# A change to a kernel

A Trainium2 kernel in raw Bass. Each change is traced through the code before it is run; then its result is given, and at the end why.

## The inputs

From the reference program:

~~~python
kernel_name = 'mk_dlrm_tower_d1_rec_r8_fe93c4'
~~~

The reference program's inputs, by name, type and shape:

~~~text
dense_ctx: float32 [2048, 16]
ids: int32 [2048, 27]
tbl_0: float32 [1000, 128]
tbl_1: float32 [1250, 128]
tbl_2: float32 [1000, 128]
tbl_3: float32 [1000, 128]
tbl_4: float32 [12500, 128]
tbl_5: float32 [1250, 128]
tbl_6: float32 [1000, 128]
tbl_7: float32 [1000, 128]
tbl_8: float32 [12500, 128]
tbl_9: float32 [125000, 128]
tbl_10: float32 [12500, 128]
tbl_11: float32 [1000, 128]
tbl_12: float32 [1000, 128]
tbl_13: float32 [12500, 128]
tbl_14: float32 [12500, 128]
tbl_15: float32 [12500, 128]
tbl_16: float32 [1250, 128]
tbl_17: float32 [12500, 128]
tbl_18: float32 [1000, 128]
tbl_19: float32 [12500, 128]
tbl_20: float32 [1000, 128]
tbl_21: float32 [1000, 128]
tbl_22: float32 [1000, 128]
tbl_23: float32 [1000, 128]
tbl_24: float32 [12500, 128]
tbl_25: float32 [1000, 128]
tbl_26: float32 [1000, 128]
W_top1: float32 [367, 512]
b_top1: float32 [512]
W_top2: float32 [512, 256]
b_top2: float32 [256]
W_top3: float32 [256, 1]
~~~

## The kernel

This version passes the check below.

~~~python
from contextlib import ExitStack
import numpy as np
import concourse.bass as bass
from concourse import mybir
F32 = mybir.dt.float32
F32R = mybir.dt.float32r
I32 = mybir.dt.int32
ALU = mybir.AluOpType
ACT = mybir.ActivationFunctionType
B = 2048
F = 27
D = 128
CTX = 16
H1, H2 = 512, 256
P = 128
MT = 256
NM = B // MT
HALF = MT // P
FS = 32
J = 4
GROUPS = -(-F // J)
ONE_HOT = (11, 12, 20, 21, 22, 23, 25, 26)
ROWS = 1000
TP = 125
TC = ROWS // TP
CG = 4
GT = TC // CG
GATHER = tuple(f for f in range(F) if f not in ONE_HOT)
COLUMNS = GATHER + ONE_HOT
NX = len(ONE_HOT)
OH_SLOTS = 4
STAGES = 3
def pairs(features):
    return [features[i:i + 2] for i in range(0, len(features), 2)]
OH_UNITS = pairs(ONE_HOT)
QUADS = [GATHER[i:i + 4] for i in range(0, len(GATHER), 4)]
GA_UNITS = [(q, h) for h in range(HALF) for q in QUADS]
NI = len(OH_UNITS)
NJ = len(GA_UNITS)
PARTS = (range(0, len(QUADS)), range(len(QUADS), NJ))
OG_AT = [GT * sum(len(u) for u in OH_UNITS[:n]) for n in range(NI + 1)]
NOG = OG_AT[NI]
assert NOG % OH_SLOTS == 0
NL = 7
NB = 8
BS = MT // NB
ZP = 4
NG = BS // 4
ORDER = [("ids", 1), ("split", 0), ("hot", 0), ("row", 0), ("ids", 2), ("row", 1), ("hot", 1), ("layer", 0),
         ("row", 2), ("layer", 1), ("ids", 3), ("hot", 2), ("row", 3), ("layer", 2), ("layer", 3),
         ("row", 4), ("hot", 3), ("ids", NI), ("layer", 4), ("layer", 5),
         ("row", 5), ("layer", 6), ("gram", 0), ("row", 6), ("gram", 1), ("row", 7), ("gram", 2), ("row", 8), ("row", 9),
         ("gram", 3), ("gram", 4), ("gram", 5), ("gram", 6), ("gram", 7)]
UNITS = [w for w in ORDER if w[0] in ("hot", "row")]
SPLIT_W1 = {3: 0, 4: 1, 5: 2, 6: 3}
NU = len(UNITS)
assert NU == NI + NJ and NU % 2 == 0
FIRST_HALF = 1 + max(v for v, (kind, n) in enumerate(UNITS) if kind == "hot" or n in PARTS[0])
def cover():
    at = [[q] for q in range(4)]
    for r in range(1, GROUPS):
        for q in range(4):
            at[q].append((r + 3) % GROUPS if q == (r - 1) % 4 else at[q][-1])
    return at
def layers_of(at):
    ends = [r for r in range(GROUPS) if r == GROUPS - 1 or at[r] != at[r + 1]]
    return [(min((r + 1) * J, F), at[r]) for r in reversed(ends)]
assert GROUPS == 7
COVER = cover()
PAINT = [layers_of(COVER[q]) for q in range(4)]
LAYERS = max(len(layers) for layers in PAINT)
ACT_SAMPLES = [(0, 1) for b in range(NB)]
DVE_SAMPLES = [tuple(s for s in range(4) if s not in ACT_SAMPLES[b]) for b in range(NB)]
def copies(samples, b, t=0):
    return LAYERS * sum(len(s) for s in samples) * t + LAYERS * sum(len(s) for s in samples[:b])
def known(t):
    return isinstance(t, int)
def build(nc, ids, ids_t, ctx_t, tables, w1z, b1, w2, b2, w3, out):
    ctx = ExitStack()
    with ctx:
        def sb(name, shape, dt=F32):
            return ctx.enter_context(nc.sbuf_tensor(name, shape, dt))
        def sem(name):
            return ctx.enter_context(nc.semaphore(name))
        ident = sb("ident", [P, P])
        row_of = sb("row_of", [P, TC])
        sel = sb("sel", [NX, NX, P], F32R)
        ids_rows = [sb(f"ids_rows{i}", [P, HALF, F], I32) for i in range(2)]
        ids_f = sb("ids_f", [NX, B], F32R)
        stage = sb("stage", [P, STAGES * TC * D])
        tab_hi = sb("tab_hi", [P, NX, TC, D], F32R)
        tab_lo = sb("tab_lo", [P, NX, TC, D], F32R)
        one_hot = sb("one_hot", [P, OH_SLOTS, CG, MT], F32R)
        rows = sb("rows", [P, NJ, 4, D])
        x = sb("x", [P, MT, FS])
        z = sb("z", [P, J, MT])
        z_hi = sb("z_hi", [P, J, MT], F32R)
        z_lo = sb("z_lo", [P, J, MT], F32R)
        w1_hi = sb("w1_hi", [P, J, H1], F32R)
        w1_lo = sb("w1_lo", [P, J, H1], F32R)
        w2_sb = sb("w2_sb", [P, H1 // P, H2])
        w3_sb = sb("w3_sb", [P, H2 // P])
        b1_sb = sb("b1_sb", [P, H1 // P])
        b2_sb = sb("b2_sb", [P, H2 // P])
        h1 = stage[:, 0:H1 // P * MT].rearrange("p (k b) -> p k b", b=MT)
        h2 = stage[:, H1 // P * MT:(H1 + H2) // P * MT].rearrange("p (k b) -> p k b", b=MT)
        y = sb("y", [P, B // P])
        y_rows = sb("y_rows", [B // P, P])
        ids_ps = ctx.enter_context(nc.psum_tensor("ids_ps", [P, 2, 512], F32))
        x_ps = ctx.enter_context(nc.psum_tensor("x_ps", [P, 2, 512], F32))
        g_ps = ctx.enter_context(nc.psum_tensor("g_ps", [P, 4, 512], F32))
        ids_loaded = [sem(f"ids_loaded{i}") for i in range(2)]
        idsr_loaded = sem("idsr_loaded")
        tab_loaded = [sem(f"tab_loaded{i}") for i in range(STAGES)]
        tab_hi_done = sem("tab_hi_done")
        tab_lo_done = sem("tab_lo_done")
        w1_loaded = sem("w1_loaded")
        w1_hi_done = sem("w1_hi_done")
        w1_lo_done = sem("w1_lo_done")
        w_loaded = sem("w_loaded")
        ident_zero = sem("ident_zero")
        ident_done = sem("ident_done")
        row_done = sem("row_done")
        const_done = sem("const_done")
        pads_done = sem("pads_done")
        ids_bcast = sem("ids_bcast")
        oh_ready = sem("oh_ready")
        oh_used = sem("oh_used")
        gathered = [sem(f"gathered{j}") for j in range(NJ)]
        transposed = sem("transposed")
        x_out = sem("x_out")
        gram_ready = sem("gram_ready")
        z_act = sem("z_act")
        z_dve = sem("z_dve")
        z_hi_done = sem("z_hi_done")
        z_lo_done = sem("z_lo_done")
        ctx_loaded = sem("ctx_loaded")
        l_ready = sem("l_ready")
        l_out = sem("l_out")
        y_turned = sem("y_turned")
        y_copied = sem("y_copied")
        y_stored = sem("y_stored")
        stage_ids = rows[0:NX, NJ - 4:NJ, :, :].rearrange("p j i d -> p (j i d)").bitcast(I32)
        assert 4 * 4 * D == B
        stage_tab = [stage[0:TP, i * TC * D:(i + 1) * TC * D] for i in range(STAGES)]
        stage_w1 = stage[:, 0:J * H1]
        def flat(table):
            return table.rearrange("p c d -> p (c d)")
        def row_slots(j):
            features, h = GA_UNITS[j]
            return [(i, f, h) for i, f in enumerate(features)]
        def macro_tiles(engine, body):
            body(0, True, False)
            with engine.Fori(1, NM - 1) as t:
                body(t, False, False)
            body(NM - 1, False, True)
        def copy_blocks(engine, copy, t, b, samples, signal):
            src = g_ps[:, 2 * (b % 2):2 * (b % 2) + 2, 0:4 * 4 * F].rearrange("p a (g s m) -> p a g s m", g=4, s=4)
            dst = z[:, :, b * BS:(b + 1) * BS].rearrange("p j (a g s) -> p a g s j", g=4, s=4)
            for n, (k, s) in enumerate((k, s) for k in range(LAYERS) for s in samples[b]):
                if k:
                    engine.wait_ge(signal, copies(samples, b, t) + n - len(samples[b]) + 1)
                for q in range(4):
                    if k < len(PAINT[q]):
                        nr, group = PAINT[q][k]
                        c, nj = group * J, min(J, F - group * J)
                        last = copy(dst[32 * q:32 * q + nr, :, :, s, 0:nj], src[32 * s:32 * s + nr, :, :, s, c:c + nj])
                last.then_inc(signal, 1)
        block = ctx.enter_context(nc.Block())
        @block.sync
        def _(sp):
            def load_ids(t, part):
                sp.dma_start(ids_rows[part][:, :, :],
                             ids.rearrange("(c p) f -> p c f", p=P)[:, bass.ds(t * HALF, HALF), :]).then_inc(ids_loaded[part], 16)
            for part in range(2):
                load_ids(0, part)
            for i, f in enumerate(ONE_HOT):
                sp.dma_start(stage_ids[i:i + 1, :], ids_t[f:f + 1, :]).then_inc(idsr_loaded, 16)
            for i in range(NX):
                if i >= STAGES:
                    sp.wait_ge(tab_lo_done, i - STAGES + 1)
                sp.dma_start(stage_tab[i % STAGES],
                             tables[ONE_HOT[i]].rearrange("(p c) d -> p (c d)", c=TC)).then_inc(tab_loaded[i % STAGES], 16)
            sp.dma_start(w2_sb[:, :, :], w2.rearrange("(k p) n -> p k n", p=P)).then_inc(w_loaded, 16)
            with nc.allow_non_contiguous_dma(reason="biases and the last layer's weights, once"):
                sp.dma_start(w3_sb[:, :], w3.rearrange("(k p) n -> p (k n)", p=P)).then_inc(w_loaded, 16)
                sp.dma_start(b1_sb[:, :], b1.rearrange("(k p) -> p k", p=P)).then_inc(w_loaded, 16)
                sp.dma_start(b2_sb[:, :], b2.rearrange("(k p) -> p k", p=P)).then_inc(w_loaded, 16)
            sp.wait_ge(tab_lo_done, NX)
            sp.dma_start(stage_w1, w1z.rearrange("p j k -> p (j k)")).then_inc(w1_loaded, 16)
            def load_context(t):
                for q in range(4):
                    sp.dma_start(z[32 * q + F:32 * q + F + CTX // 4, 0, :],
                                 ctx_t[q * CTX // 4:(q + 1) * CTX // 4, bass.ds(t * MT, MT)]).then_inc(ctx_loaded, 16)
            def body(t, first, last):
                if first:
                    sp.wait_ge(pads_done, 1)
                else:
                    sp.wait_ge(z_lo_done, ZP * t)
                    sp.nop(nofuse=True)
                load_context(t)
                if last:
                    return
                for part, units in enumerate(PARTS):
                    for j in units:
                        sp.wait_ge(gathered[j], 16 * len(row_slots(j)) * (t + 1))
                        sp.nop(nofuse=True)
                    load_ids(t + 1, part)
            macro_tiles(sp, body)
        @block.gpsimd
        def _(pool):
            pool.memset(ident[:, :], 0.0).then_inc(ident_zero, 1)
            pool.wait_ge(ident_zero, 1)
            pool.affine_select(out=ident[:, :], in_=ident[:, :], compare_op=ALU.not_equal, fill=1.0,
                               base=0, pattern=[[-1, P]], channel_multiplier=1).then_inc(ident_done, 1)
            pool.iota(row_of[:, :], pattern=[[1, TC]], base=0, channel_multiplier=TC,
                      allow_small_or_imprecise_dtypes=True).then_inc(row_done, 1)
            def body(t, first, last):
                for j in range(NJ):
                    if first and j == NJ - 4:
                        pool.wait_ge(const_done, 2)
                    part = int(j in PARTS[1])
                    if j in (PARTS[0][0], PARTS[1][0]):
                        pool.wait_ge(ids_loaded[part], 16 * t + 16)
                        pool.nop(nofuse=True)
                    if not first:
                        pool.wait_ge(transposed, NJ * (t - 1) + j + 1)
                        pool.nop(nofuse=True)
                    for i, f, h in row_slots(j):
                        pool.indirect_dma_start(
                            out=rows[:, j, i, :], out_offset=None, in_=tables[f][:, :],
                            in_offset=bass.IndirectOffsetOnAxis(ap=ids_rows[part][:, h, f:f + 1], axis=0),
                        ).then_inc(gathered[j], 16)
            macro_tiles(pool, body)
        @block.vector
        def _(dve):
            dve.wait_ge(ident_done, 1)
            dve.tensor_copy(sel[:, :, :], ident[0:NX, 0:NX].unsqueeze(2).to_broadcast([NX, NX, P])).then_inc(const_done, 1)
            dve.wait_ge(idsr_loaded, 16 * NX)
            dve.tensor_copy(ids_f[:, :], stage_ids).then_inc(const_done, 1)
            dve.wait_ge(row_done, 1)
            def split_tables(u):
                for i in range(2 * u, 2 * u + 2):
                    dve.wait_ge(tab_hi_done, i + 1)
                    dve.tensor_tensor(flat(tab_lo[0:TP, i, :, :]), stage_tab[i % STAGES],
                                      flat(tab_hi[0:TP, i, :, :]).bitcast(F32), ALU.subtract).then_inc(tab_lo_done, 1)
            def make_one_hots(t, u, groups):
                for n in groups:
                    at = OG_AT[u] + n
                    dve.wait_ge(ids_bcast, NI * t + u + 1)
                    if not (known(t) and t == 0 and at < OH_SLOTS):
                        dve.wait_ge(oh_used, NOG * t + at - OH_SLOTS + 1)
                    i, c = n // GT, n % GT * CG
                    dve.tensor_tensor(one_hot[0:TP, at % OH_SLOTS, :, :],
                                      ids_ps[0:TP, u % 2, i * MT:(i + 1) * MT].unsqueeze(1).to_broadcast([TP, CG, MT]),
                                      row_of[0:TP, c:c + CG].unsqueeze(2).to_broadcast([TP, CG, MT]),
                                      ALU.is_equal).then_inc(oh_ready, 1)
            def all_groups(u):
                return range(OG_AT[u + 1] - OG_AT[u])
            def split_z(t, part):
                dve.wait_ge(z_hi_done, ZP * t + part + 1)
                cols = slice(part * MT // ZP, (part + 1) * MT // ZP)
                dve.tensor_tensor(z_lo[:, :, cols], z[:, :, cols], z_hi[:, :, cols].bitcast(F32),
                                  ALU.subtract).then_inc(z_lo_done, 1)
            def body(t, first, last):
                for kind, n in ORDER:
                    if kind == "ids" and n < NI:
                        if first:
                            split_tables(n)
                        make_one_hots(t, n, all_groups(n))
                    elif kind == "split" and not first:
                        for part in range(ZP):
                            split_z(t - 1, part)
                    elif kind == "ids" and not last:
                        make_one_hots(t + 1, 0, all_groups(0))
                    elif first and kind == "layer" and n == 2:
                        dve.memset(z[:, :, :], 0.0).then_inc(pads_done, 1)
                        dve.memset(x[:, :, F:FS], 0.0).then_inc(pads_done, 1)
                    elif first and kind == "layer" and n in SPLIT_W1:
                        j = SPLIT_W1[n]
                        dve.wait_ge(w1_hi_done, j + 1)
                        dve.tensor_tensor(w1_lo[:, j, :], stage_w1[:, j * H1:(j + 1) * H1], w1_hi[:, j, :].bitcast(F32),
                                          ALU.subtract).then_inc(w1_lo_done, 1)
                    elif kind == "gram":
                        dve.wait_ge(gram_ready, NB * t + n + 1)
                        copy_blocks(dve, dve.tensor_copy, t, n, DVE_SAMPLES, z_dve)
                        if last and n and n % (NB // ZP) == 0:
                            split_z(t, n * ZP // NB - 1)
            split_tables(0)
            make_one_hots(0, 0, all_groups(0))
            macro_tiles(dve, body)
            split_z(NM - 1, ZP - 1)
        @block.scalar
        def _(act):
            def split_tables(u):
                for i in range(2 * u, 2 * u + 2):
                    act.wait_ge(tab_loaded[i % STAGES], 16 * (i // STAGES + 1))
                    act.copy(flat(tab_hi[0:TP, i, :, :]), stage_tab[i % STAGES]).then_inc(tab_hi_done, 1)
            def copy_x(t, v):
                kind, n = UNITS[v]
                if kind == "hot":
                    act.wait_ge(oh_used, NOG * t + OG_AT[n + 1])
                    unit, s0, ns = OH_UNITS[n], 0, MT
                else:
                    act.wait_ge(transposed, NJ * t + n + 1)
                    unit, h = GA_UNITS[n]
                    s0, ns = h * P, P
                c = COLUMNS.index(unit[0])
                assert COLUMNS[c:c + len(unit)] == tuple(unit)
                act.copy(x[:, s0:s0 + ns, c:c + len(unit)],
                         x_ps[:, v % 2, 0:len(unit) * ns].rearrange("p (f b) -> p b f", b=ns)).then_inc(x_out, 1)
            def layer_out(t, n):
                if known(t) and t == 0 and n == 0:
                    act.wait_ge(w_loaded, 16 * 4)
                act.wait_ge(l_ready, NL * t + n + 1)
                ps = g_ps[:, n % 4, 0:MT]
                if n < 4:
                    act.activation(h1[:, n, :], ps, ACT.Relu, bias=b1_sb[:, n:n + 1]).then_inc(l_out, 1)
                elif n < 6:
                    act.activation(h2[:, n - 4, :], ps, ACT.Relu, bias=b2_sb[:, n - 4:n - 3]).then_inc(l_out, 1)
                else:
                    act.copy(y[:, bass.ds(t * HALF, HALF)], ps[:, 0:HALF]).then_inc(l_out, 1)
            def split_z(t, part):
                act.wait_ge(z_act, copies(ACT_SAMPLES, (part + 1) * NB // ZP, t))
                act.wait_ge(z_dve, copies(DVE_SAMPLES, (part + 1) * NB // ZP, t))
                act.wait_ge(ctx_loaded, 64 * t + 64)
                cols = slice(part * MT // ZP, (part + 1) * MT // ZP)
                act.copy(z_hi[:, :, cols], z[:, :, cols]).then_inc(z_hi_done, 1)
            def body(t, first, last):
                v = 0
                for kind, n in ORDER:
                    if first and kind == "ids" and n < NI:
                        split_tables(n)
                    if kind in ("hot", "row"):
                        copy_x(t, v)
                        v += 1
                    elif kind == "layer" and not first:
                        layer_out(t - 1, n)
                    elif kind == "layer" and n in SPLIT_W1:
                        j = SPLIT_W1[n]
                        if j == 0:
                            act.wait_ge(w1_loaded, 16)
                        act.copy(w1_hi[:, j, :], stage_w1[:, j * H1:(j + 1) * H1]).then_inc(w1_hi_done, 1)
                    elif kind == "split" and not first:
                        for part in range(ZP):
                            split_z(t - 1, part)
                    elif kind == "gram":
                        act.wait_ge(gram_ready, NB * t + n + 1)
                        copy_blocks(act, act.copy, t, n, ACT_SAMPLES, z_act)
                        if last and n and n % (NB // ZP) == 0:
                            split_z(t, n * ZP // NB - 1)
            split_tables(0)
            macro_tiles(act, body)
            split_z(NM - 1, ZP - 1)
            for n in range(NL):
                layer_out(NM - 1, n)
            act.wait_ge(y_turned, 1)
            act.copy(y_rows[:, :], g_ps[0:B // P, 0, 0:P]).then_inc(y_copied, 1)
            act.wait_ge(y_copied, 1)
            act.dma_start(out.rearrange("(i p) o -> i (p o)", p=P), y_rows[:, :]).then_inc(y_stored, 16)
            act.wait_ge(y_stored, 16)
        @block.tensor
        def _(pe):
            def broadcast_ids(t, u):
                same_bank = [w for w in range(NI) if w % 2 == u % 2]
                before = same_bank[same_bank.index(u) - 1]
                if before < u:
                    pe.wait_ge(oh_ready, NOG * t + OG_AT[before + 1])
                elif not (known(t) and t == 0):
                    pe.wait_ge(oh_ready, NOG * (t - 1) + OG_AT[before + 1])
                pe.nop(nofuse=True)
                for i in range(len(OH_UNITS[u])):
                    last = pe.matmul(ids_ps[:, u % 2, i * MT:(i + 1) * MT], sel[:, 2 * u + i, :],
                                     ids_f[:, bass.ds(t * MT, MT)], start=True, stop=True)
                last.then_inc(ids_bcast, 1)
            def x_bank_free(t, v):
                if not (known(t) and t == 0 and v < 2):
                    pe.wait_ge(x_out, NU * t + v - 1)
            def hot_unit(t, v, u):
                if known(t) and t == 0:
                    pe.wait_ge(tab_lo_done, 2 * u + 2)
                x_bank_free(t, v)
                for i in range(len(OH_UNITS[u])):
                    dst = x_ps[:, v % 2, i * MT:(i + 1) * MT]
                    for c in range(TC):
                        at = OG_AT[u] + i * GT + c // CG
                        if c % CG == 0:
                            pe.wait_ge(oh_ready, NOG * t + at + 1)
                        hot = one_hot[0:TP, at % OH_SLOTS, c % CG, :]
                        pe.matmul(dst, tab_hi[0:TP, 2 * u + i, c, :], hot, start=(c == 0), stop=False)
                        last = pe.matmul(dst, tab_lo[0:TP, 2 * u + i, c, :], hot, start=False, stop=(c == TC - 1))
                        if c % CG == CG - 1:
                            last.then_inc(oh_used, 1)
            def row_unit(t, v, j):
                x_bank_free(t, v)
                n = len(row_slots(j))
                pe.wait_ge(gathered[j], 16 * n * t + 16 * n)
                for i, _, _ in row_slots(j):
                    last = pe.transpose(x_ps[:, v % 2, i * P:(i + 1) * P], rows[:, j, i, :], ident[:, :])
                last.then_inc(transposed, 1)
            def layer(t, n):
                dst = g_ps[:, n % 4, 0:MT]
                if n < 4:
                    cols = slice(n * P, (n + 1) * P)
                    if n == 0:
                        pe.wait_ge(z_hi_done, ZP * t + ZP)
                    for j in range(J):
                        pe.matmul(dst, w1_hi[:, j, cols], z_hi[:, j, :], start=(j == 0), stop=False)
                    for j in range(J):
                        pe.matmul(dst, w1_lo[:, j, cols], z_hi[:, j, :], start=False, stop=False)
                    if n == 0:
                        pe.wait_ge(z_lo_done, ZP * t + ZP)
                    for j in range(J):
                        last = pe.matmul(dst, w1_hi[:, j, cols], z_lo[:, j, :], start=False, stop=(j == J - 1))
                elif n < 6:
                    cols = slice((n - 4) * P, (n - 3) * P)
                    for k in range(H1 // P):
                        if n == 4:
                            pe.wait_ge(l_out, NL * t + k + 1)
                        last = pe.matmul(dst, w2_sb[:, k, cols], h1[:, k, :], start=(k == 0), stop=(k == H1 // P - 1))
                else:
                    pe.wait_ge(l_out, NL * t + 6)
                    for h in range(HALF):
                        for k in range(H2 // P):
                            last = pe.matmul(dst[:, h:h + 1], h2[:, k, h * P:(h + 1) * P], w3_sb[:, k:k + 1],
                                             start=(k == 0), stop=(k == H2 // P - 1))
                last.then_inc(l_ready, 1)
            def gram_batch(t, b):
                if not (known(t) and t == 0 and b < 2):
                    pe.wait_ge(z_act, copies(ACT_SAMPLES, b - 1, t) if b else copies(ACT_SAMPLES, NB - 1, t - 1))
                    pe.wait_ge(z_dve, copies(DVE_SAMPLES, b - 1, t) if b else copies(DVE_SAMPLES, NB - 1, t - 1))
                for g in range(NG):
                    s0 = b * BS + 4 * g
                    last = pe.matmul(g_ps[:, 2 * (b % 2) + g // 4, (g % 4) * 4 * F:(g % 4 + 1) * 4 * F],
                                     x[:, s0:s0 + 4, :].rearrange("p b f -> p (b f)"), x[:, s0:s0 + 4, 0:F],
                                     start=True, stop=True)
                last.then_inc(gram_ready, 1)
            def body(t, first, last):
                v = 0
                for kind, n in ORDER:
                    if kind == "ids":
                        if n < NI:
                            broadcast_ids(t, n)
                        elif not last:
                            broadcast_ids(t + 1, 0)
                    elif kind == "hot":
                        hot_unit(t, v, n)
                        v += 1
                    elif kind == "row":
                        row_unit(t, v, n)
                        v += 1
                    elif kind == "gram":
                        if first and n == 0:
                            pe.wait_ge(pads_done, 2)
                        if n == 0:
                            pe.wait_ge(x_out, NU * t + FIRST_HALF)
                        elif n == NB // 2:
                            pe.wait_ge(x_out, NU * t + NU)
                        if not first and n < 2:
                            pe.wait_ge(l_out, NL * t - 1 + n)
                        gram_batch(t, n)
                    elif kind == "layer" and not first:
                        layer(t - 1, n)
            pe.wait_ge(ident_done, 1)
            pe.wait_ge(const_done, 2)
            broadcast_ids(0, 0)
            macro_tiles(pe, body)
            for n in range(NL):
                layer(NM - 1, n)
            pe.wait_ge(l_out, NL * NM)
            pe.transpose(g_ps[0:B // P, 0, 0:P], y[:, :], ident[:, :]).then_inc(y_turned, 1)
def w1_rows():
    unused = F * (F - 1) // 2 + CTX
    at = np.full((4, 32, J), unused)
    for q in range(4):
        for n in range(F):
            group = COVER[q][n // J]
            for j in range(min(J, F - group * J)):
                m = group * J + j
                if group != n // J or n < m:
                    a, b = sorted((COLUMNS[n], COLUMNS[m]))
                    at[q, n, j] = a * F - a * (a + 1) // 2 + b - a - 1
        at[q, F:F + CTX // 4, 0] = F * (F - 1) // 2 + np.arange(q * CTX // 4, (q + 1) * CTX // 4)
    assert sorted(at[at < unused]) == list(range(unused))
    return at.reshape(P, J)
def kernel(**inputs):
    import concourse.bacc as bacc
    from concourse.bass_utils import run_bass_kernel_spmd as run
    nc = bacc.Bacc("TRN2", target_bir_lowering=False, num_devices=1)
    arrays = {}
    def given(name, a):
        a = np.ascontiguousarray(a)
        arrays["in_" + name] = a
        return nc.dram_tensor("in_" + name, a.shape, mybir.dt.from_np(a.dtype), kind="ExternalInput").ap()
    w1 = np.asarray(inputs["W_top1"])
    w1z = np.concatenate([w1, np.zeros((1, H1), w1.dtype)])[w1_rows()]
    ids = np.asarray(inputs["ids"])
    args = [given("ids", ids), given("ids_t", ids.T), given("ctx_t", np.asarray(inputs["dense_ctx"]).T),
            [given(f"tbl_{f}", inputs[f"tbl_{f}"]) for f in range(F)],
            given("w1z", w1z), given("b_top1", inputs["b_top1"]), given("W_top2", inputs["W_top2"]),
            given("b_top2", inputs["b_top2"]), given("W_top3", inputs["W_top3"])]
    out = nc.dram_tensor("out_0", (B, 1), F32, kind="ExternalOutput").ap()
    build(nc, *args, out)
    r = run(nc, [arrays], core_ids=[0])
    return r.results[0]["out_0"]
~~~

## The check

Each version is built for the chip and then run in the instruction-level simulator with its race detector on. The run must end, and the outputs must be finite and agree with the reference within bounds. A version can fail by a data race, a semaphore race, a deadlock, NaN or inf, wrong values, a read of memory that it has not written, or a refusal by the build. The simulator fills memory that was never written with NaN and refuses most reads of bytes that still belong to an earlier tile.

## Change 1, to the kernel above

~~~diff
--- before.py
+++ after.py
@@ -23,23 +23,22 @@
 ROWS = 1000
 TP = 125
 TC = ROWS // TP
-CG = 4
-GT = TC // CG
+UF = 2
+CG = 2
+GU = TC // CG
 GATHER = tuple(f for f in range(F) if f not in ONE_HOT)
 COLUMNS = GATHER + ONE_HOT
 NX = len(ONE_HOT)
+ID_RUNS = sum(f - 1 not in ONE_HOT for f in ONE_HOT)
 OH_SLOTS = 4
 STAGES = 3
-def pairs(features):
-    return [features[i:i + 2] for i in range(0, len(features), 2)]
-OH_UNITS = pairs(ONE_HOT)
+OH_UNITS = [ONE_HOT[i:i + UF] for i in range(0, NX, UF)]
 QUADS = [GATHER[i:i + 4] for i in range(0, len(GATHER), 4)]
 GA_UNITS = [(q, h) for h in range(HALF) for q in QUADS]
 NI = len(OH_UNITS)
 NJ = len(GA_UNITS)
 PARTS = (range(0, len(QUADS)), range(len(QUADS), NJ))
-OG_AT = [GT * sum(len(u) for u in OH_UNITS[:n]) for n in range(NI + 1)]
-NOG = OG_AT[NI]
+NOG = GU * NI
 assert NOG % OH_SLOTS == 0
 NL = 7
 NB = 8
@@ -48,9 +47,9 @@
 NG = BS // 4
 ORDER = [("ids", 1), ("split", 0), ("hot", 0), ("row", 0), ("ids", 2), ("row", 1), ("hot", 1), ("layer", 0),
          ("row", 2), ("layer", 1), ("ids", 3), ("hot", 2), ("row", 3), ("layer", 2), ("layer", 3),
-         ("row", 4), ("hot", 3), ("ids", NI), ("layer", 4), ("layer", 5),
-         ("row", 5), ("layer", 6), ("gram", 0), ("row", 6), ("gram", 1), ("row", 7), ("gram", 2), ("row", 8), ("row", 9),
-         ("gram", 3), ("gram", 4), ("gram", 5), ("gram", 6), ("gram", 7)]
+         ("row", 4), ("hot", 3), ("ids", NI), ("row", 5), ("gram", 0), ("layer", 4), ("gram", 1),
+         ("row", 6), ("row", 7), ("gram", 2), ("layer", 5), ("row", 8), ("row", 9), ("gram", 3), ("layer", 6),
+         ("gram", 4), ("gram", 5), ("gram", 6), ("gram", 7)]
 UNITS = [w for w in ORDER if w[0] in ("hot", "row")]
 SPLIT_W1 = {3: 0, 4: 1, 5: 2, 6: 3}
 NU = len(UNITS)
@@ -90,7 +89,8 @@
         stage = sb("stage", [P, STAGES * TC * D])
         tab_hi = sb("tab_hi", [P, NX, TC, D], F32R)
         tab_lo = sb("tab_lo", [P, NX, TC, D], F32R)
-        one_hot = sb("one_hot", [P, OH_SLOTS, CG, MT], F32R)
+        ids_sb = sb("ids_sb", [P, 2, UF * MT])
+        one_hot = sb("one_hot", [P, OH_SLOTS, CG, UF * MT], F32R)
         rows = sb("rows", [P, NJ, 4, D])
         x = sb("x", [P, MT, FS])
         z = sb("z", [P, J, MT])
@@ -106,7 +106,8 @@
         h2 = stage[:, H1 // P * MT:(H1 + H2) // P * MT].rearrange("p (k b) -> p k b", b=MT)
         y = sb("y", [P, B // P])
         y_rows = sb("y_rows", [B // P, P])
-        ids_ps = ctx.enter_context(nc.psum_tensor("ids_ps", [P, 2, 512], F32))
+        ids_ps = ctx.enter_context(nc.psum_tensor("ids_ps", [P, 512], F32))
+        l_ps = ctx.enter_context(nc.psum_tensor("l_ps", [P, 512], F32))
         x_ps = ctx.enter_context(nc.psum_tensor("x_ps", [P, 2, 512], F32))
         g_ps = ctx.enter_context(nc.psum_tensor("g_ps", [P, 4, 512], F32))
         ids_loaded = [sem(f"ids_loaded{i}") for i in range(2)]
@@ -124,6 +125,7 @@
         const_done = sem("const_done")
         pads_done = sem("pads_done")
         ids_bcast = sem("ids_bcast")
+        ids_copied = sem("ids_copied")
         oh_ready = sem("oh_ready")
         oh_used = sem("oh_used")
         gathered = [sem(f"gathered{j}") for j in range(NJ)]
@@ -149,6 +151,12 @@
         def row_slots(j):
             features, h = GA_UNITS[j]
             return [(i, f, h) for i, f in enumerate(features)]
+        def layer_ps(n):
+            if n < 4:
+                return g_ps[:, n, 0:MT]
+            if n < 6:
+                return l_ps[:, (n - 4) * MT:(n - 3) * MT]
+            return l_ps[:, 0:HALF]
         def macro_tiles(engine, body):
             body(0, True, False)
             with engine.Fori(1, NM - 1) as t:
@@ -172,11 +180,15 @@
             def load_ids(t, part):
                 sp.dma_start(ids_rows[part][:, :, :],
                              ids.rearrange("(c p) f -> p c f", p=P)[:, bass.ds(t * HALF, HALF), :]).then_inc(ids_loaded[part], 16)
-            for part in range(2):
-                load_ids(0, part)
-            for i, f in enumerate(ONE_HOT):
-                sp.dma_start(stage_ids[i:i + 1, :], ids_t[f:f + 1, :]).then_inc(idsr_loaded, 16)
+            load_ids(0, 0)
+            runs = [i for i in range(NX) if i == 0 or ONE_HOT[i] != ONE_HOT[i - 1] + 1] + [NX]
+            assert len(runs) == ID_RUNS + 1
+            for i, end in zip(runs, runs[1:]):
+                f = ONE_HOT[i]
+                sp.dma_start(stage_ids[i:end, :], ids_t[f:f + end - i, :]).then_inc(idsr_loaded, 16)
             for i in range(NX):
+                if i == 2:
+                    load_ids(0, 1)
                 if i >= STAGES:
                     sp.wait_ge(tab_lo_done, i - STAGES + 1)
                 sp.dma_start(stage_tab[i % STAGES],
@@ -218,7 +230,7 @@
             def body(t, first, last):
                 for j in range(NJ):
                     if first and j == NJ - 4:
-                        pool.wait_ge(const_done, 2)
+                        pool.wait_ge(const_done, 3)
                     part = int(j in PARTS[1])
                     if j in (PARTS[0][0], PARTS[1][0]):
                         pool.wait_ge(ids_loaded[part], 16 * t + 16)
@@ -236,27 +248,26 @@
         def _(dve):
             dve.wait_ge(ident_done, 1)
             dve.tensor_copy(sel[:, :, :], ident[0:NX, 0:NX].unsqueeze(2).to_broadcast([NX, NX, P])).then_inc(const_done, 1)
-            dve.wait_ge(idsr_loaded, 16 * NX)
-            dve.tensor_copy(ids_f[:, :], stage_ids).then_inc(const_done, 1)
+            dve.memset(z[:, :, :], 0.0).then_inc(pads_done, 1)
+            dve.wait_ge(idsr_loaded, 16 * ID_RUNS)
+            dve.tensor_copy(ids_f[:, 0:MT], stage_ids[:, 0:MT]).then_inc(const_done, 1)
+            dve.memset(x[:, :, F:FS], 0.0).then_inc(pads_done, 1)
             dve.wait_ge(row_done, 1)
             def split_tables(u):
                 for i in range(2 * u, 2 * u + 2):
                     dve.wait_ge(tab_hi_done, i + 1)
                     dve.tensor_tensor(flat(tab_lo[0:TP, i, :, :]), stage_tab[i % STAGES],
                                       flat(tab_hi[0:TP, i, :, :]).bitcast(F32), ALU.subtract).then_inc(tab_lo_done, 1)
-            def make_one_hots(t, u, groups):
-                for n in groups:
-                    at = OG_AT[u] + n
-                    dve.wait_ge(ids_bcast, NI * t + u + 1)
+            def make_one_hots(t, u):
+                dve.wait_ge(ids_copied, NI * t + u + 1)
+                for g in range(GU):
+                    at = GU * u + g
                     if not (known(t) and t == 0 and at < OH_SLOTS):
                         dve.wait_ge(oh_used, NOG * t + at - OH_SLOTS + 1)
-                    i, c = n // GT, n % GT * CG
-                    dve.tensor_tensor(one_hot[0:TP, at % OH_SLOTS, :, :],
-                                      ids_ps[0:TP, u % 2, i * MT:(i + 1) * MT].unsqueeze(1).to_broadcast([TP, CG, MT]),
-                                      row_of[0:TP, c:c + CG].unsqueeze(2).to_broadcast([TP, CG, MT]),
-                                      ALU.is_equal).then_inc(oh_ready, 1)
-            def all_groups(u):
-                return range(OG_AT[u + 1] - OG_AT[u])
+                    for c in range(CG):
+                        last = dve.tensor_scalar(one_hot[0:TP, at % OH_SLOTS, c, :], ids_sb[0:TP, u % 2, :],
+                                                 row_of[0:TP, g * CG + c:g * CG + c + 1], None, ALU.is_equal)
+                    last.then_inc(oh_ready, 1)
             def split_z(t, part):
                 dve.wait_ge(z_hi_done, ZP * t + part + 1)
                 cols = slice(part * MT // ZP, (part + 1) * MT // ZP)
@@ -267,15 +278,12 @@
                     if kind == "ids" and n < NI:
                         if first:
                             split_tables(n)
-                        make_one_hots(t, n, all_groups(n))
+                        make_one_hots(t, n)
                     elif kind == "split" and not first:
                         for part in range(ZP):
                             split_z(t - 1, part)
                     elif kind == "ids" and not last:
-                        make_one_hots(t + 1, 0, all_groups(0))
-                    elif first and kind == "layer" and n == 2:
-                        dve.memset(z[:, :, :], 0.0).then_inc(pads_done, 1)
-                        dve.memset(x[:, :, F:FS], 0.0).then_inc(pads_done, 1)
+                        make_one_hots(t + 1, 0)
                     elif first and kind == "layer" and n in SPLIT_W1:
                         j = SPLIT_W1[n]
                         dve.wait_ge(w1_hi_done, j + 1)
@@ -287,7 +295,8 @@
                         if last and n and n % (NB // ZP) == 0:
                             split_z(t, n * ZP // NB - 1)
             split_tables(0)
-            make_one_hots(0, 0, all_groups(0))
+            make_one_hots(0, 0)
+            dve.tensor_copy(ids_f[:, MT:B], stage_ids[:, MT:B]).then_inc(const_done, 1)
             macro_tiles(dve, body)
             split_z(NM - 1, ZP - 1)
         @block.scalar
@@ -296,10 +305,17 @@
                 for i in range(2 * u, 2 * u + 2):
                     act.wait_ge(tab_loaded[i % STAGES], 16 * (i // STAGES + 1))
                     act.copy(flat(tab_hi[0:TP, i, :, :]), stage_tab[i % STAGES]).then_inc(tab_hi_done, 1)
+            def copy_ids(t, u):
+                act.wait_ge(ids_bcast, NI * t + u + 1)
+                if u > 1:
+                    act.wait_ge(oh_ready, NOG * t + GU * (u - 1))
+                elif u == 1 and not (known(t) and t == 0):
+                    act.wait_ge(oh_ready, NOG * t)
+                act.copy(ids_sb[:, u % 2, :], ids_ps[:, :]).then_inc(ids_copied, 1)
             def copy_x(t, v):
                 kind, n = UNITS[v]
                 if kind == "hot":
-                    act.wait_ge(oh_used, NOG * t + OG_AT[n + 1])
+                    act.wait_ge(oh_used, NOG * t + GU * (n + 1))
                     unit, s0, ns = OH_UNITS[n], 0, MT
                 else:
                     act.wait_ge(transposed, NJ * t + n + 1)
@@ -313,13 +329,13 @@
                 if known(t) and t == 0 and n == 0:
                     act.wait_ge(w_loaded, 16 * 4)
                 act.wait_ge(l_ready, NL * t + n + 1)
-                ps = g_ps[:, n % 4, 0:MT]
+                ps = layer_ps(n)
                 if n < 4:
                     act.activation(h1[:, n, :], ps, ACT.Relu, bias=b1_sb[:, n:n + 1]).then_inc(l_out, 1)
                 elif n < 6:
                     act.activation(h2[:, n - 4, :], ps, ACT.Relu, bias=b2_sb[:, n - 4:n - 3]).then_inc(l_out, 1)
                 else:
-                    act.copy(y[:, bass.ds(t * HALF, HALF)], ps[:, 0:HALF]).then_inc(l_out, 1)
+                    act.copy(y[:, bass.ds(t * HALF, HALF)], ps).then_inc(l_out, 1)
             def split_z(t, part):
                 act.wait_ge(z_act, copies(ACT_SAMPLES, (part + 1) * NB // ZP, t))
                 act.wait_ge(z_dve, copies(DVE_SAMPLES, (part + 1) * NB // ZP, t))
@@ -329,8 +345,10 @@
             def body(t, first, last):
                 v = 0
                 for kind, n in ORDER:
-                    if first and kind == "ids" and n < NI:
-                        split_tables(n)
+                    if kind == "ids" and not (last and n == NI):
+                        copy_ids(t, n)
+                        if first and n < NI:
+                            split_tables(n)
                     if kind in ("hot", "row"):
                         copy_x(t, v)
                         v += 1
@@ -349,6 +367,7 @@
                         copy_blocks(act, act.copy, t, n, ACT_SAMPLES, z_act)
                         if last and n and n % (NB // ZP) == 0:
                             split_z(t, n * ZP // NB - 1)
+            copy_ids(0, 0)
             split_tables(0)
             macro_tiles(act, body)
             split_z(NM - 1, ZP - 1)
@@ -362,15 +381,14 @@
         @block.tensor
         def _(pe):
             def broadcast_ids(t, u):
-                same_bank = [w for w in range(NI) if w % 2 == u % 2]
-                before = same_bank[same_bank.index(u) - 1]
-                if before < u:
-                    pe.wait_ge(oh_ready, NOG * t + OG_AT[before + 1])
-                elif not (known(t) and t == 0):
-                    pe.wait_ge(oh_ready, NOG * (t - 1) + OG_AT[before + 1])
+                if known(t) and t == 0:
+                    if u:
+                        pe.wait_ge(ids_copied, u)
+                else:
+                    pe.wait_ge(ids_copied, NI * t + u)
                 pe.nop(nofuse=True)
                 for i in range(len(OH_UNITS[u])):
-                    last = pe.matmul(ids_ps[:, u % 2, i * MT:(i + 1) * MT], sel[:, 2 * u + i, :],
+                    last = pe.matmul(ids_ps[:, i * MT:(i + 1) * MT], sel[:, UF * u + i, :],
                                      ids_f[:, bass.ds(t * MT, MT)], start=True, stop=True)
                 last.then_inc(ids_bcast, 1)
             def x_bank_free(t, v):
@@ -380,16 +398,16 @@
                 if known(t) and t == 0:
                     pe.wait_ge(tab_lo_done, 2 * u + 2)
                 x_bank_free(t, v)
-                for i in range(len(OH_UNITS[u])):
+                for i in range(UF):
                     dst = x_ps[:, v % 2, i * MT:(i + 1) * MT]
                     for c in range(TC):
-                        at = OG_AT[u] + i * GT + c // CG
-                        if c % CG == 0:
+                        at = GU * u + c // CG
+                        if i == 0 and c % CG == 0:
                             pe.wait_ge(oh_ready, NOG * t + at + 1)
-                        hot = one_hot[0:TP, at % OH_SLOTS, c % CG, :]
-                        pe.matmul(dst, tab_hi[0:TP, 2 * u + i, c, :], hot, start=(c == 0), stop=False)
-                        last = pe.matmul(dst, tab_lo[0:TP, 2 * u + i, c, :], hot, start=False, stop=(c == TC - 1))
-                        if c % CG == CG - 1:
+                        hot = one_hot[0:TP, at % OH_SLOTS, c % CG, i * MT:(i + 1) * MT]
+                        pe.matmul(dst, tab_hi[0:TP, UF * u + i, c, :], hot, start=(c == 0), stop=False)
+                        last = pe.matmul(dst, tab_lo[0:TP, UF * u + i, c, :], hot, start=False, stop=(c == TC - 1))
+                        if i == UF - 1 and c % CG == CG - 1:
                             last.then_inc(oh_used, 1)
             def row_unit(t, v, j):
                 x_bank_free(t, v)
@@ -399,7 +417,7 @@
                     last = pe.transpose(x_ps[:, v % 2, i * P:(i + 1) * P], rows[:, j, i, :], ident[:, :])
                 last.then_inc(transposed, 1)
             def layer(t, n):
-                dst = g_ps[:, n % 4, 0:MT]
+                dst = layer_ps(n)
                 if n < 4:
                     cols = slice(n * P, (n + 1) * P)
                     if n == 0:
@@ -442,6 +460,8 @@
                         if n < NI:
                             broadcast_ids(t, n)
                         elif not last:
+                            if first:
+                                pe.wait_ge(const_done, 3)
                             broadcast_ids(t + 1, 0)
                     elif kind == "hot":
                         hot_unit(t, v, n)
@@ -457,7 +477,7 @@
                         elif n == NB // 2:
                             pe.wait_ge(x_out, NU * t + NU)
                         if not first and n < 2:
-                            pe.wait_ge(l_out, NL * t - 1 + n)
+                            pe.wait_ge(l_out, NL * t - NL + 2 * n + 2)
                         gram_batch(t, n)
                     elif kind == "layer" and not first:
                         layer(t - 1, n)
~~~

### Trace

1. The hunks in diff order.
- Constants: `UF = 2`, `CG = 2`, `GU = 4`, `ID_RUNS`; `NOG = GU * NI` = 16.
- `ORDER`: gram 0 and gram 1 move ahead of most late layers; layers 4, 5 and 6 now sit among the grams.
- SBUF: new `ids_sb` [P, 2, 512]; `one_hot` becomes [P, 4, 2, 512].
- PSUM: `ids_ps` drops to one bank; new one-bank `l_ps`. New semaphore `ids_copied`.
- `layer_ps(n)`: layers 0-3 in `g_ps` banks 0-3; layers 4 and 5 in the two halves of `l_ps`; layer 6 in its first two columns.
- SP: id rows load in runs; `load_ids(0, 1)` is issued later. Pool: waits `const_done` 3.
- DVE: early memsets, `ids_f` written in two parts, one-hots by `tensor_scalar` from `ids_sb`.
- ACT: `copy_ids`; layer reads go through `layer_ps`.
- PE: new waits in `broadcast_ids`, new `hot_unit` grouping, layer destinations, and the gram wait on `l_out`.

2. Space. PSUM: `ids_ps` 1 + `l_ps` 1 + `x_ps` 2 + `g_ps` 4 = 8 banks, which is exactly the limit. `one_hot` stays at 16384 B per partition and `ids_sb` adds 4096 B. The large buffers plus this come to about 198200 B, against about 212992 B usable. It fits.

3. Id loading. `ONE_HOT` starts runs at indices 0, 2 and 6 (features 11, 20, 25), so `runs` = [0, 2, 6, 8] and `ID_RUNS` = 3. DVE waits for 48, which is the total from three DMAs. The slices `stage_ids[0:2]`, `[2:6]`, `[6:8]` write all eight rows that DVE reads.

4. `const_done` and `ids_f`. DVE raises it to 1 (sel), 2 (columns 0:256) and 3 (columns 256:2048). Tile 0 broadcasts read only columns 0:256, after `pe.wait_ge(const_done, 2)`. Could tile 1 read unwritten columns? `pe.wait_ge(const_done, 3)` stands before `broadcast_ids(1, 0)`. Pool waits for 3 before overwriting `rows[6..9]`, where `stage_ids` lives. Closed.

5. Pads. The z memset gives `pads_done` 1 and the x memset gives 2, both from DVE in order. SP loads context into z after 1; PE starts gram 0 after 2. Tile 0's `copy_x` writes only columns below F, disjoint from the x memset.

6. `ids_ps` and `ids_sb`. PE broadcast of unit u waits `ids_copied` NI*t+u, so ACT has emptied the one bank. ACT overwrites slot u%2 after the one-hots of unit u-2: u=2 waits 16t+4 (unit 0 made), u=3 waits 16t+8, u=4 waits 16t+12 (unit 2, same slot 0), and u=1 for t>0 waits 16t (unit 3 of the previous tile). DVE waits `ids_copied` 4t+u+1; for the next tile's unit 0 this is 4t+5, which is the copy of `n == NI`. The counts agree in the first, middle and last tiles; the last skips n=4 on all three engines.

7. One-hots. `tensor_scalar` takes an SBUF fp32 tensor and a [125, 1] fp32 pointer scalar, and writes F32R in SBUF; both operands start at partition 0. Only the second of the two instructions increments `oh_ready`. The PSUM page of the Trainium skill calls the VectorE queue strict FIFO with updates on completion, so the first has ended. PE's i=0 pass reads all four slots and the i=1 pass releases them; does this need a fifth slot? A unit is exactly four groups and `OH_SLOTS` is 4, so no. DVE for unit u waits until unit u-1's groups are used: at=4 waits `oh_used` 1. PE's hot 0 follows ids 1 and needs only unit 0's one-hots, made earlier. No cycle there.

8. In `x_ps`, feature 0's accumulation over c=0..7 ends before feature 1 starts in the same bank, so the clearing done by `start` hits a finished group. `copy_x` waits `oh_used` 16t+4(n+1), reached on the last matmul. Closed.

9. Gram against layers 0-3. Gram 0 writes banks 0 and 1 and waits `l_out` 7(t-1)+2; gram 1 writes banks 2 and 3 and waits 7(t-1)+4. ACT has then read those banks. `FIRST_HALF` is 9 (hot 3 is v=8); row 5 at v=9 writes only the second half of x. Closed.

10. `l_ps`. PE `layer(t-1, 4)` writes `l_ps[:, 0:256]`; ACT reads that after `l_ready`. PE `layer(t-1, 5)` writes `l_ps[:, 256:512]` on the same 128 partitions. Does PE wait for the ACT read of layer 4 first? In `layer`, the branch `elif n < 6` waits only `if n == 4: pe.wait_ge(l_out, NL * t + k + 1)`, at most 4 layers out. For n=5 there is no wait at all.

11. Does another wait order it inside a tile? Between layers 4 and 5 PE runs gram 1, row 6, row 7 and gram 2. Gram 1 waits on the previous tile's copies. Row 6 (v=10) waits `x_out` 14t+9; row 7 (v=11) waits 14t+10, which row 5 (v=9) completes. Gram 2 waits for the gram 0 copies. On ACT the order is row 5, gram 0, layer 4, gram 1, so every one of ACT's own increments among these precedes its layer 4 read. Nothing closes it.

12. The tail is plainer: `for n in range(NL): layer(NM - 1, n)` issues layer 5 directly behind layer 4. Layer 4's last matmul raises `l_ready`; ACT begins `act.activation(h2[:, 0, :], ...)` on the bank while PE streams four fp32 matmuls of layer 5 into its other half. The columns are disjoint, but the skill's PSUM page says a TensorE write and a ScalarE read in one bank and quadrant collide even at disjoint columns, and that the guard must be by bank and quadrant. Before the change layers 4 and 5 used `g_ps` banks 0 and 1. The gram copies respect this rule, since ACT takes quadrants 0-1 and DVE 2-3.

13. Remaining reuse. Layer 6 waits `l_out` 7t+6, so both halves have been read. The next layer 4 waits for a count beyond the previous layer 6. `h1`, `h2`, z and `z_hi` reuse follows from PE order and the `l_ready`, `z_lo_done` and gram waits.

14. Weighing. Counts, shapes and waits agree everywhere except `l_ps`, where ACT's read of layer 4 and PE's write of layer 5 in one bank have no order, and the tail makes them adjacent in time. No deadlock or unwritten read turned up. The bytes themselves are disjoint, so values would be right; the failure depends on the detector judging PSUM by bank, which the check's aim at the chip makes likely. The forecast is a PSUM bank conflict.

Verdict before the run: it fails with a data race (chance of passing: 23 in 100).

### Result

The version failed with a data race.

~~~text
PsumBankConflict: PSUM bank conflict (core 0): PE WRITE(l_ps) and the earlier Activation READ(l_ps) both use PSUM bank 1, partitions 0-31, and nothing orders them: the earlier instruction is Activation instruction #234 and engine PE is only synchronized with Activation instructions through #233.
Prior Instruction I-2000 : ACT Activation wait:S[l_ready]>=R[Activation_tmp_1997] out=[dt.float32@stage_set+1024:[[3072, 128], [1, 256]]] in=[dt.float32@l_ps_set:[[512, 128], [1, 256]], dt.float32@b2_sb_set:[[2, 128], [1, 1]], 1, 0] func=ActivationFunctionType.Relu  update:S[l_out]++1
Current Instruction I-3316 :  PE Matmult out=[dt.float32@l_ps_set+256:[[512, 128], [1, 256]]] in=[dt.float32@stage_set:[[3072, 128], [1, 256]], dt.float32@w2_sb_set+128:[[1024, 128], [1, 128]]] start_tensor_calc=True stop_tensor_calc=False tile_size=(128, 128) tile_position=(0, 0) 
~~~

## Trying a fix

Steps 10 to 12 found it: instruction #234, I-2000, is layer 4's bias read of `l_ps`; I-3316 is layer 5's first matmul at `l_ps_set+256`, and PE is synchronized only through #233. Layer 5 needs a wait for layer 4's `l_out`.

~~~diff
--- before.py
+++ after.py
@@ -433,4 +433,6 @@
                 elif n < 6:
                     cols = slice((n - 4) * P, (n - 3) * P)
+                    if n == 5:
+                        pe.wait_ge(l_out, NL * t + 5)
                     for k in range(H1 // P):
                         if n == 4:
~~~

ACT's fifth `l_out` increment of tile t follows its layer 4 read, so `NL * t + 5` orders the bank before layer 5 in the loop and the tail. ACT reaches that read needing only PE work issued earlier, so no cycle appears. Layer 6 already waits for count 6, and the next layer 4 for later counts. The remaining risk is a later fault that the conflict hid, likely only in the last tile or tail; the recounted waits there hold. Chance of passing: 90 in 100.

The patched version passed the check.

The run confirms that waiting for `NL * t + 5` closes the conflict in loop and tail with no deadlock; it was not run on a chip. The patch cures the fault and gives up only the overlap of ACT's layer 4 read with layer 5's matmuls. Moving layer 5 behind gram 3 would order the loop, but not the tail. Layer 4's read of `l_ps` is the Relu's input, not a "bias read"; its bias is `b2_sb`. Nor does ACT need "only PE work": `copy_ids` also waits for DVE's `oh_ready`.

## Why change 1 failed

The Trainium skill's PSUM page sets the rule by bank and quadrant: a TensorE write and a ScalarE read must not overlap there, disjoint columns included. Before the change layers 4 and 5 used `g_ps` banks 0 and 1 through `n % 4`, so layer 5 needed no wait for layer 4's read. On a chip an overlap raises PSUM_COLLISION and mostly spoils the read, so a run on a chip can give wrong values.

The trace in hindsight. The forecast before the first run was right. Steps 10 and 11 decided it, and they hold: gram 2's wait for the gram 0 copies is the last ordering with ACT before layer 5, and ACT reads layer 4 after its own gram 0 copies. The reported Relu waits on a register, so the reported pair is the loop's. The result settles step 14's doubt: the detector does judge PSUM by bank and quadrant, even with disjoint columns. Step 14's "so values would be right" does not follow for a chip, where a colliding read can return wrong data although the bytes are disjoint.

To carry over. When results that had separate PSUM banks are packed into one, check that something orders each TensorE write against another engine's accesses to the same bank and quadrant, whichever columns they touch, in the loop and in the tail.
